# A change to a kernel

A Trainium2 kernel in raw Bass. Each change is traced through the code before it is run; then its result is given, and at the end why.

## The inputs

The reference program's inputs, by name, type and shape:

~~~text
x: float32 [64, 256, 256]
ctx_1024: float32 [64, 77, 256]
L0_xattn_wq: float32 [256, 1024]
L0_xattn_wk: float32 [256, 1024]
L0_xattn_wv: float32 [256, 1024]
L0_xattn_wo: float32 [1024, 256]
L0_xattn_norm_w: float32 [256]
L1_xattn_mq_w: float32 [16, 256, 16]
L1_xattn_mq_b: float32 [16, 16]
L1_xattn_mk_w: float32 [16, 256, 16]
L1_xattn_mk_b: float32 [16, 16]
L1_xattn_mv_w: float32 [16, 256, 16]
L1_xattn_mv_b: float32 [16, 16]
L1_xattn_m_proj_w: float32 [256, 256]
L1_xattn_m_proj_b: float32 [256]
L1_xattn_cq_w: float32 [16, 256, 16]
L1_xattn_cq_b: float32 [16, 16]
L1_xattn_ck_w: float32 [16, 256, 16]
L1_xattn_ck_b: float32 [16, 16]
L1_xattn_cv_w: float32 [16, 256, 16]
L1_xattn_cv_b: float32 [16, 16]
L1_xattn_c_proj_w: float32 [256, 256]
L1_xattn_c_proj_b: float32 [256]
L1_xattn_f_w1: float32 [256, 1024]
L1_xattn_f_b1: float32 [1024]
L1_xattn_f_w2: float32 [1024, 256]
L1_xattn_f_b2: float32 [256]
L1_xattn_ln1_g: float32 [256]
L1_xattn_ln1_b: float32 [256]
L1_xattn_ln2_g: float32 [256]
L1_xattn_ln2_b: float32 [256]
L1_xattn_ln3_g: float32 [256]
L1_xattn_ln3_b: float32 [256]
~~~

## The kernel

This version passes the check below. Parts that the changes do not touch are left out, as marked.

~~~python
from contextlib import ExitStack
import concourse.bass as bass
from concourse import mybir
ALU = mybir.AluOpType
ACT = mybir.ActivationFunctionType
AX_X = mybir.AxisListType.X
AX_XY = mybir.AxisListType.XY
F32 = mybir.dt.float32
F32R = mybir.dt.float32r
BF16 = mybir.dt.bfloat16
P = 128
EPS_RMS = 1e-6
# ... lines 13 to 15 left out
MASKED = -1e30
RINGS = {"bank": 8, "split": 1, "chain": 1, "max": 1, "summed": 1}
FIRST = 24
USES = {
# ... lines 20 to 217 left out
def steps(text):
    order, stages, banks = [], {}, {}
    for word in text.split():
        word, _, taken = word.partition(":")
        step = step_of(word.rstrip("+-"))
# ... lines 223 to 226 left out
def parts_of(text):
    items = []
    for word in text.split():
        word, _, part = word.partition("/")
# ... lines 231 to 237 left out
def tagged(text):
    for word in text.split():
        word, _, taken = word.partition(":")
        word, _, part = word.partition("/")
        name, _, tag = word.partition("@")
# ... lines 243 to 312 left out
def signals(plan):
    given = {r: [] for r in RINGS}
    for key in plan.pe:
        taken = plan.banks[key]
# ... lines 317 to 320 left out
    for step, part, tag in plan.dve:
        uses, key = USES[step[0]], (step, tag)
# ... lines 323 to 332 left out
        for _, _, s in given:
            uses[r][s] += 1
    return uses
class View:
    def __init__(self, of, past):
        self.of, self.past, self.seen = of, past, set()
    def next(self, step):
        self.seen.add(step)
        return self.of[step]
    def source(self, step):
# ... lines 343 to 348 stand in the diff
        opens, closes = opening_steps(plan), closing_steps(plan)
        of = {key: {"place": k, "opens": opens.get(key), "closes": closes.get(key), **{r: [None] * n for r, n in USES[key[0][0]].items()}}
              for k, key in enumerate(plan.steps)}
        for ring, given in signals(plan).items():
            at = [0] * RINGS[ring]
            for key, j, s in given:
                at[s] += 1
                value, total = before[ring][s] + at[s], sum(before[ring]) + sum(at)
                if per_turn is not None:
# ... lines 358 to 363 stand in the diff
            self.views[tag] = View({step: u for (step, t), u in of.items() if t == tag}, older)
    def entry(self, step, tag):
        view = self.views[tag]
        return self.batch[tag], view.next(step), step[0], view
    def pe_steps(self):
        for step, tag in self.plan.pe:
            yield (step, *self.entry(step, tag))
    def act_items(self):
        for step, part, tag in self.plan.act:
            yield (step, part, *self.entry(step, tag))
    def dve_items(self):
        for step, part, tag in self.plan.dve:
# ... lines 376 to 379 left out
def wait(eng, sem, value):
    if not (isinstance(value, int) and value < 1):
        eng.wait_ge(sem, value)
def decoder(nc, x, ctx, w, out):
    NB, T, C = x.shape
    S = ctx.shape[1]
    H = 16
    KT = C // P
    TT = T // P
# ... lines 389 to 399 left out
    with ExitStack() as stack:
        def sb(name, shape, dt=F32):
            return stack.enter_context(nc.sbuf_tensor(name, shape, dt))
        def sem(name):
            return stack.enter_context(nc.semaphore(name))
# ... lines 405 to 408 left out
        def split_pair(names, place):
            for n in names:
                rows, cols = w[n].shape
                wh[n] = place("hi_" + n, [P, rows // P, cols], F32R)
                wl[n] = place("lo_" + n, [P, rows // P, cols], F32R)
        split_pair(split_names, sb)
        keys_of = nc.dram_tensor("keys_of", [M0, P, NB * S], F32, kind="Internal").ap()
        values_of = nc.dram_tensor("values_of", [NB * S, H * D0], F32, kind="Internal").ap()
        cross_keys = nc.dram_tensor("cross_keys", [KT, 2, P, NB * S], F32, kind="Internal").ap()
# ... lines 418 to 424 stand in the diff
        bias_h, minus_bias = sb("bias_h", [P, MF]), sb("minus_bias", [P, MF])
        qbias = sb("qbias", [P, 2, KT])
        kbias = sb("kbias", [P, 2, KT, 2])
        row = sb("row", [P, 3, C])
        head_of32 = sb("head_of32", [P, H], F32R)
        xin = sb("xin", [P, TT, C])
        stats = sb("stats", [P, 3, TT, 6])
        mv = sb("mv", [P, 3, TT, 2])
        q0T = sb("q0T", [P, M0, T])
        k0bd = sb("k0bd", [P, M0, 2, S])
        kcbd = sb("kcbd", [P, KT, 2, S])
        vc = sb("vc", [P, H // 2, 3 * D1])
        x1 = sb("x1", [P, TT, C])
        xr = sb("xr", [P, TT, C])
# ... lines 439 to 453 stand in the diff
        with ExitStack() as early:
            def early_sb(name, shape, dt=F32):
                return early.enter_context(nc.sbuf_tensor(name, shape, dt))
            split_pair(early_names, early_sb)
            cin = early_sb("cin", [P, WINDOWS, C])
            ctT = [(early_sb(f"cTh{i}", [P, KT, GROUP * S], F32R), early_sb(f"cTl{i}", [P, KT, GROUP * S], F32R))
# ... lines 460 to 463 left out
            vcring = early_sb("vcring", [P, VCRING, H // 2, 3 * D1])
        split_pair(late_names, sb)
        xTh, xTl = sb("xTh", [P, KT, T], F32R), sb("xTl", [P, KT, T], F32R)
        v0 = sb("v0", [P, H * D0])
# ... lines 468 to 476 stand in the diff
        def flat(tile):
            return tile[:].rearrange("p k q -> p (k q)")
# ... lines 479 to 484 stand in the diff
        chain = sem("chain")
        x_in, xres_in, c_in = sem("x_in"), sem("xres_in"), sem("c_in")
        x_used, x1_used = sem("x_used"), sem("x1_used")
        batch_in, batch_read = ({n: sem(n + what) for n in BATCH} for what in ("_in", "_read"))
        stored = {n: [sem(f"{n}_stored{i}") for i in range(places)]
                  for n, places in (("k0", KRING), ("kc", KCRING), ("v0", VRING), ("vc", VCRING))}
        stat_ready = [sem(f"stat_ready{i}") for i in range(3)]
        rstd_ready = [sem(f"rstd_ready{i}") for i in range(3)]
        norm_ready = [sem(f"norm_ready{i}") for i in range(3)]
        x1_ready, xr_ready = sem("x1_ready"), sem("xr_ready")
        y_ready, y_stored = sem("y_ready"), sem("y_stored")
        summed_up, rows_in = sem("summed_up"), sem("rows_in")
        w_in = [sem(f"w_in{i}") for i in range(14)]
        w_hi, w_lo = sem("w_hi"), sem("w_lo")
        hidden_spread, value_spread, rows_made = sem("hidden_spread"), sem("value_spread"), sem("rows_made")
        consts_in, consts_made, tables_made = sem("consts_in"), sem("consts_made"), sem("tables_made")
        setup_step = sem("setup_step")
        def bank(s):
            return ps[:, s, :]
        x_v = x.rearrange("b (t p) c -> b p t c", p=P)
        out_v = out.rearrange("b (t p) c -> b p t c", p=P)
# ... lines 506 to 514 stand in the diff
                                                    and WEIGHTS[x[0][1]][2] is None)}
        LO_COUNT = {step[1]: k + 1 for k, step in enumerate(x[0] for x in HEAD.dve if x[0][0] == "w")}
        BIAS = {"mq": 0, "mk": 1, "mv": 2, "cq": 3}
        def staged(i):
            rows, cols = w[WEIGHTS[i][0]].shape
            return WEIGHTS[i][3][:, 0:rows // P * cols].rearrange("p (k n) -> p k n", n=cols)
# ... lines 521 to 530 left out
            run(Counts(TAIL, behind, (NB - 3, NB - 2, NB - 1), past=Counts(LOOP, last_turn, None), past_tags={0: 0, 1: 2}))
        def probs_slot(step, r):
            n = step[0]
            if n == "tr0":
# ... lines 535 to 543 stand in the diff
            if step == ("turn", 0):
                return xTh[:], xTl[:], KT, T
# ... lines 546 to 552 stand in the diff
            return zTh[:, :, ts], zTl[:, :, ts], KT, P
        def tokens(w):
            return min(P, GROUP * S - w * P)
        def windows(j):
# ... lines 557 to 574 left out
        def _(sp):
# ... lines 576 to 581 left out
            def context_windows(g):
# ... lines 583 to 586 left out
                sp.dma_start(cin[0:GROUP * S - full_rows, WINDOWS - 1, :], rows[full_rows:]).then_inc(c_in, 16)
            def load_batch(name, b):
# ... lines 589 to 596 left out
                elif name == "v0":
                    sp.dma_start(v0[0:S, :], batch_at(values_b, b, "a s n -> (a s) n")).then_inc(ready, 16)
# ... lines 599 to 615 left out
            sp.dma_start(row[:, :, :], w["rows"].unsqueeze(0).to_broadcast([P, 3, C])).then_inc(rows_in, 16)
            def run(part):
                for step, b, u, n, c in part.pe_steps():
# ... lines 619 to 639 left out
                    if u["closes"] and more:
                        s, v, _ = u["bank"][-1]
                        sp.wait_ge(full[s], v)
                        sp.sem_inc(batch_read[u["closes"]], 1)
                        load_batch(u["closes"], b + 1)
            def early_step(step, u, n):
                s, v, _ = u["bank"][0]
                if n == "b":
                    after = {"f1": ("wo0", "f1"), "mq": ("cp", "mq")}.get(WEIGHTS[step[1]][0])
                    if after:
                        sp.wait_ge(free[s], v)
                        split_over(after[1])
                        load(after[0])
                elif n == "ct":
                    if step[2] == (WINDOWS - 1) // 2 and step[1] + 1 < GROUPS:
                        sp.wait_ge(full[s], v)
                        context_windows(step[1] + 1)
                elif n == "ka":
                    g, hf, m = step[1:]
                    sp.wait_ge(free[s], v)
# ... lines 660 to 669 left out
                elif n == "va":
                    g, wi, h = step[1:]
                    sp.wait_ge(free[s], v)
# ... lines 673 to 682 left out
                    return tensor[b]
                return tensor[bass.ds(b, 1)].rearrange("a p t c -> (a p) t c")
            orders(sp, run)
            sp.wait_ge(y_stored, 16 * NB + 16)
# ... lines 687 to 693 stand in the diff
            nc.gpsimd.memset(k0bd[:], 0.0).then_inc(consts_made, 1)
# ... lines 695 to 701 stand in the diff
            def inverse_root(stage, ready, ts):
                pool.wait_ge(stat_ready[stage], ready)
                nc.gpsimd.tensor_tensor(rstd[:, stage, ts], veps[:, stage, ts], minus_half[:, ts],
                                        ALU.pow).then_inc(rstd_ready[stage], 1)
            def run(part):
                for step, b, u, n, c in part.pe_steps():
                    if n == "rms":
                        inverse_root(0, b + 1, slice(0, TT))
# ... lines 710 to 712 left out
                    elif n == "norm" and step[1] > 1:
# ... lines 714 to 717 left out
                        nc.gpsimd.tensor_tensor(xr[:, t, :], xs[:, t, :], row[:, k - 1, :], ALU.add).then_inc(xr_ready, 1)
                    elif n == "norm" and step[1] == 1:
# ... lines 720 to 723 left out
                        nc.gpsimd.tensor_tensor(x1[:, t, :], x1[:, t, :], row[:, 0, :], ALU.add).then_inc(x1_ready, 1)
            orders(pool, run)
        @block.scalar
        def _(act):
            def copy(o, i):
                return nc.scalar.copy(o, i)
            def landed(u, j=0):
                s, v, _ = u["bank"][j]
                act.wait_ge(full[s], v)
                return s
            def value_columns(dst, src, s):
                for e in range(2):
                    ins = copy(dst[:, :, 2 * D1 * e:2 * D1 * e + D1],
                               src.rearrange("p (g e d) -> p e g d", e=2, d=D1)[:, e])
                ins.then_inc(free[s], 1)
            def exponential_sums(u, j, w, heads, width, signal=None):
                (s, _, _), (_, _, total) = u["bank"][j], u["max"][j]
# ... lines 741 to 757 stand in the diff
                k = key_count(step) if step[0] == "ka" else value_count(step)
                if k >= places:
                    act.wait_ge(stored[name][k % places], 16 * (k // places))
                return k % places
            def pair_keys(dst, s, width, which):
                for m in range(KT):
                    for e in range(2):
                        ins = nc.scalar.activation(dst[:, m, e, :], bank(s)[:, m * width:(m + 1) * width], ACT.Identity,
                                                   bias=kbias[:, which, m, e:e + 1], scale=parity[:, e:e + 1])
                ins.then_inc(free[s], 1)
            def run(part):
                for step, r, b, u, n, c in part.act_items():
                    if n in ("turn", "pv", "pv0"):
                        hi, _, rows, cols = split_tile(step)
# ... lines 772 to 774 left out
                        copy(hi, bank(s)[:, 0:rows * cols].rearrange("p (a b) -> p a b", b=cols)).then_inc(hi_done, 1)
                    elif n == "q0":
                        s = landed(u)
                        copy(q0T[:, 2 * step[1]:2 * step[1] + 2, :],
                             bank(s).rearrange("p (a b) -> p a b", b=T)).then_inc(free[s], 1)
# ... lines 780 to 787 left out
                    elif n == "ka":
                        s, m = landed(u), step[3]
                        place = ring_free(step)
                        if m < M0:
                            copy(kring[:, place, :], bank(s)[:, 0:HALF]).then_inc(free[s], 1)
                            continue
                        act.wait_ge(tables_made, 1)
                        for e in range(2):
                            ins = nc.scalar.activation(kcring[:, place, e, :], bank(s)[:, 0:HALF], ACT.Identity,
                                                       bias=kbias[:, 1, m - M0, e:e + 1], scale=parity[:, e:e + 1])
                        ins.then_inc(free[s], 1)
                    elif n == "va":
                        s, t, h = landed(u), tokens(step[2]), step[3]
                        place = ring_free(step)
                        if h < 2:
                            copy(vring[0:t, place, :], bank(s)[0:t, :]).then_inc(free[s], 1)
                        else:
                            value_columns(vcring[0:t, place, :, :], bank(s)[0:t, 0:C], s)
                    elif n == "v1":
                        s = landed(u)
                        value_columns(v1[:, :, :, :].rearrange("p t g d -> p (t g) d"), bank(s), s)
# ... lines 809 to 825 stand in the diff
                        copy(dst[:, :, :, t * P:(t + 1) * P],
                             bank(s)[0:S, :].rearrange("p (a e q) -> p a e q", a=2, e=2)).then_inc(free[s], 1)
                    elif n == "sk2":
                        s = landed(u, r)
                        nc.scalar.activation(probs_slot(step, r)[0:S], bank(s)[0:S, :], ACT.Exp).then_inc(free[s], 1)
                    elif n in ("skA", "skB"):
                        s = landed(u, r)
                        nc.scalar.activation(probs_slot(step, r), bank(s), ACT.Exp).then_inc(free[s], 1)
                    elif n == "w":
# ... lines 835 to 837 left out
                        src = staged(i)
                        for k in pieces(i):
                            if g is None:
                                ins = nc.scalar.copy(wh[name][:, k, :], src[:, k, :])
                            else:
                                ins = nc.scalar.activation(wh[name][:, k, :], src[:, k, :], ACT.Copy,
                                                           scale=gain[:, g, k.start:k.stop])
                        ins.then_inc(w_hi, 1)
                    elif n == "q1":
                        s = landed(u)
# ... lines 848 to 854 stand in the diff
                        if isinstance(b, int) and b == 0:
                            act.wait_ge(tables_made, 2)
                        pair_keys(k1bd, landed(u), T, 0)
                if part.settle:
                    for s, v in part.taken_by(CARRIED_SUMS):
                        act.wait_ge(free[s], v)
            act.wait_ge(consts_in, 16 * 4)
            act.wait_ge(consts_made, 9)
# ... lines 863 to 865 left out
        def _(dve):
# ... lines 867 to 871 left out
            def small_tables():
# ... lines 873 to 879 left out
                dve.sem_inc(tables_made, 1)
# ... lines 881 to 884 left out
            def shifted_tables():
# ... lines 886 to 888 left out
                dve.sem_inc(tables_made, 1)
            def split_low(i):
                n, g, _, _ = WEIGHTS[i]
                src = staged(i)
                dve.wait_ge(w_hi, HI_COUNT[i])
                for k in pieces(i):
                    scale = 1.0 if g is None else gain[:, g, k.start:k.stop]
# ... lines 896 to 898 left out
            def add_product(u, i):
                n, _, shifted, _ = WEIGHTS[i]
                (s, v, _), = u["bank"]
                dve.wait_ge(full[s], v)
                if shifted is None:
# ... lines 904 to 906 left out
                    dve.sem_inc(free[s], 1)
                    dve.sem_inc(rows_made, 1)
# ... lines 909 to 911 left out
                dve.sem_inc(free[s], 1)
                if n == "f1":
# ... lines 914 to 916 left out
                    dve.sem_inc(hidden_spread, 1)
                if n == "mv":
# ... lines 919 to 922 left out
                    dve.sem_inc(value_spread, 1)
            for bank_free in free:
                dve.sem_inc(bank_free, FIRST)
            dve.wait_ge(consts_in, 16 * 4)
            dve.wait_ge(consts_made, 9)
            def link(u, j, ins):
                _, v, _ = u["chain"][j]
                ins.then_inc(chain, 1)
                dve.wait_ge(chain, v)
            def statistics(u, src, stage, eps, tiles=range(TT)):
# ... lines 933 to 935 left out
                dve.sem_inc(aggregating, 1)
# ... lines 937 to 948 left out
            def normalise(src, stage, value, dst, tiles=range(TT)):
                dve.wait_ge(rstd_ready[stage], value)
                for t in tiles:
                    if stage == 0:
                        ins = nc.vector.tensor_scalar(dst[:, t, :], src[:, t, :], rstd[:, 0, t:t + 1], None, ALU.mult)
                    else:
                        ins = nc.vector.tensor_scalar(dst[:, t, :], src[:, t, :], mv[:, stage, t, 0:1],
                                                      rstd[:, stage, t:t + 1], ALU.subtract, ALU.mult)
                ins.then_inc(norm_ready[stage], 1)
            def low_part(u, j, hi, lo, a, b, rows=P):
                (s, _, _), (_, _, n) = u["bank"][j], u["split"][j]
                dve.wait_ge(hi_done, n)
                src = bank(s)[0:rows, 0:a * b].rearrange("p (a b) -> p a b", b=b)
                nc.vector.tensor_tensor(lo, src, hi, ALU.subtract).then_inc(free[s], 1)
            def maxima(u, j, dst, heads, width):
                s, v, _ = u["bank"][j]
# ... lines 965 to 970 stand in the diff
                if k >= places:
                    dve.wait_ge(stored[name][k % places], 16 * (k // places))
                return k % places
            def run(part):
                for step, r, b, u, n, c in part.dve_items():
# ... lines 976 to 981 left out
                    elif n == "ct":
# ... lines 983 to 990 left out
                        ins.then_inc(free[s], 1)
                    elif n == "ka":
                        m = step[3]
                        (s, v, _), = u["bank"]
                        dve.wait_ge(full[s], v)
                        place = ring_free(step)
                        if m < M0:
                            nc.vector.tensor_copy(kring[:, place, :], bank(s)[:, 0:HALF]).then_inc(free[s], 1)
# ... lines 999 to 1002 left out
                        ins.then_inc(free[s], 1)
                    elif n == "va":
                        t, h = tokens(step[2]), step[3]
                        (s, v, _), = u["bank"]
                        dve.wait_ge(full[s], v)
                        place = ring_free(step)
                        nc.vector.tensor_copy(vring[0:t, place, :], bank(s)[0:t, :]).then_inc(free[s], 1)
# ... lines 1010 to 1012 left out
                    elif n == "stat":
                        k, t = step[1:]
                        (s, v, _), = c.of[("wo", t) if k == 1 else ("proj", k - 1, t)]["bank"]
                        dve.wait_ge(free[s], v)
# ... lines 1017 to 1024 left out
                    elif n in ("turn", "pv", "pv0"):
                        hi, lo, rows, cols = split_tile(step)
                        if step == ("turn", 0):
                            dve.wait_ge(hi_done, u["split"][0][2])
                            dve.sem_inc(x_used, 1)
                        low_part(u, 0, hi.bitcast(F32), lo, rows, cols)
                    elif n == "qs0":
                        t, g = step[1:]
                        hs = slice(4 * g, 4 * g + 4)
                        if r == 0:
                            maxima(u, 0, negmax[0][:, t, hs], 4, S)
                            continue
                        s = u["bank"][0][0]
                        dve.wait_ge(summed_up, u["summed"][0][2])
                        link(u, 0, nc.vector.reciprocal(over[:, t, hs], sums[0][:, t, hs]))
                        nc.vector.tensor_tensor(rows_of_four(t, g).rearrange("p (h k) -> p h k", h=4),
                                                bank(s)[:, 0:4 * S].rearrange("p (h k) -> p h k", h=4),
# ... lines 1042 to 1057 stand in the diff
                    elif n == "wo":
                        (s, v, _), = u["bank"]
                        t = step[1]
                        dve.wait_ge(full[s], v)
                        dve.wait_ge(xres_in, b * 16 + 16)
                        nc.vector.tensor_tensor(x1[:, t, :], bank(s)[:, 0:C], x1[:, t, :],
                                                ALU.add).then_inc(free[s], 1)
                    elif n == "proj":
                        k, t = step[1:]
                        (s, v, _), = u["bank"]
                        dve.wait_ge(full[s], v)
# ... lines 1069 to 1074 left out
                        nc.vector.tensor_tensor(xs[:, t, :], bank(s)[:, 0:C], (x1 if k == 1 else xr)[:, t, :],
                                                ALU.add).then_inc(free[s], 1)
                        if k == 1 and ("proj", 1, 1 - t) in c.seen:
                            for tile in range(TT):
                                (s, v, _), = c.of[("proj", 1, tile)]["bank"]
                                dve.wait_ge(free[s], v)
                            dve.sem_inc(x1_used, 1)
                    elif n == "h":
                        (s, v, _), = u["bank"]
                        dve.wait_ge(full[s], v)
# ... lines 1085 to 1098 left out
                        ins.then_inc(free[s], 1)
                    elif n == "f2":
                        (s, v, _), = u["bank"]
                        t = step[1]
                        dve.wait_ge(full[s], v)
                        dve.wait_ge(xr_ready, b * 4 + 3 + t)
                        nc.vector.tensor_tensor(y[:, t, :], bank(s)[:, 0:C], xr[:, t, :],
                                                ALU.add).then_inc(y_ready, 1)
                        dve.wait_ge(y_ready, b * 2 + t + 1)
                        dve.sem_inc(free[s], 1)
            dve.sem_inc(y_stored, 16)
            orders(dve, run)
        @block.tensor
        def _(pe):
            for bank_full in full:
                pe.sem_inc(bank_full, FIRST)
            pe.wait_ge(consts_made, 9)
            for _ in range(10):
                pe.wait_ge(consts_made, 9)
            def take_bank(u, j=0):
                s, v, _ = u["bank"][j]
# ... lines 1120 to 1133 stand in the diff
                s = take_bank(u)
                n, _, shifted, _ = WEIGHTS[i]
                src = staged(i)
                pe.wait_ge(w_in[i], 16)
                if shifted is not None:
                    pe.wait_ge(consts_in, 16 * 4)
                    for m in range(src.shape[2] // P):
                        for k in range(KT):
                            ins = pe.matmul(bank(s)[:, m:m + 1], src[:, k, m * P:(m + 1) * P], shift[:, shifted, k:k + 1],
                                            start=(k == 0), stop=(k == KT - 1))
                else:
                    e = ("mp", "cp", "f2").index(n)
                    pe.wait_ge(hidden_spread if n == "f2" else value_spread, 1)
# ... lines 1147 to 1149 left out
                ins.then_inc(full[s], 1)
# ... lines 1151 to 1161 left out
            def columns_product(u, name, m0, th, tl):
# ... lines 1163 to 1168 left out
                ins.then_inc(full[s], 1)
            def rows_product(u, name, tiles, th, tl):
                s = take_bank(u)
                for i, t in enumerate(tiles):
                    ts = slice(t * P, (t + 1) * P)
                    for k in range(KT):
                        ins = three(bank(s)[:, i * C:(i + 1) * C], th[:, k, ts], tl[:, k, ts],
                                    wh[name][:, k, :], wl[name][:, k, :], k == 0, k == KT - 1)
                ins.then_inc(full[s], 1)
            def tail_product(u, name, th, tl, t):
# ... lines 1179 to 1183 left out
                ins.then_inc(full[s], 1)
            def run(part):
                for step, b, u, n, c in part.pe_steps():
# ... lines 1187 to 1190 left out
                    elif n == "turn":
# ... lines 1192 to 1196 left out
                        else:
                            t = step[2]
                            place, count = norm_place(g, b, t)
                            pe.wait_ge(norm_ready[place], count)
                            ins = turn_tiles(s, z1 if g == 1 else z, range(t, t + 1))
                        ins.then_inc(full[s], 1)
                    elif n == "ct":
# ... lines 1204 to 1212 left out
                        ins.then_inc(full[s], 1)
                    elif n == "ka":
# ... lines 1215 to 1224 left out
                        ins.then_inc(full[s], 1)
                    elif n == "va":
                        g, wi, h = step[1:]
                        name, cols = ("wv0", slice(512 * h, 512 * h + 512)) if h < 2 else ("cv", slice(0, C))
# ... lines 1229 to 1236 left out
                        ins.then_inc(full[s], 1)
# ... lines 1238 to 1242 left out
                    elif n == "qs0":
# ... lines 1244 to 1246 left out
                        for j in range(2):
                            m = 2 * g + j
                            ins = pe.matmul(bank(s)[:, j * 2 * S:(j + 1) * 2 * S], q0T[:, m, t * P:(t + 1) * P],
                                            k0bd[:, m, :, :], start=True, stop=True)
                        ins.then_inc(full[s], 1)
                    elif n == "qs2":
                        t = step[1]
                        landed(c, u, step)
                        for m in range(KT):
# ... lines 1256 to 1262 stand in the diff
                    elif n in ("qsA", "qsB"):
                        landed(c, u, step)
                        for m in range(KT) if n == "qsA" else step[1:2]:
                            for r in range(4):
# ... lines 1267 to 1282 stand in the diff
                        for t in range(TT):
                            ins = pe.transpose(bank(s)[:, t * P:(t + 1) * P], mparts[:, t, :, :, :]
                                               .rearrange("p g a h -> p (g a h)").bitcast(F32), ident[:])
                        ins.then_inc(full[s], 1)
                    elif n == "tr0":
# ... lines 1288 to 1290 left out
                        for j in range(4):
                            ins = pe.transpose(bank(s)[0:S, j * P:(j + 1) * P], rows_of_four(t, g)[:, j * S:(j + 1) * S],
                                               ident[:])
                        ins.then_inc(full[s], 1)
                    elif n == "sk2":
                        m = step[1]
                        landed(c, u, step)
                        for e in range(2):
                            for r in range(4):
# ... lines 1300 to 1310 stand in the diff
                    elif n in ("skA", "skB"):
                        landed(c, u, step)
                        ks, qs, ms = (slice(0, P), slice(0, T), step[1:2]) if n == "skA" else (slice(P, T), slice(P, T), range(KT))
                        heads = [(m, e) for m in ms for e in range(2)]
                        cols = 512 // len(heads)
# ... lines 1316 to 1333 stand in the diff
                    elif n == "pv0":
                        i = step[1]
                        s = take_bank(u)
                        landed(c, u, step)
                        for j in range(2):
                            for e in range(2):
                                h = 4 * i + 2 * j + e
                                ins = pe.matmul(bank(s)[D0 * e:D0 * e + D0, j * T:(j + 1) * T], v0[0:S, D0 * h:D0 * h + D0],
                                                probs_slot(("tr0", 0, i), e)[0:S, j * T:(j + 1) * T], start=True, stop=True)
                        ins.then_inc(full[s], 1)
                    elif n == "pv":
# ... lines 1345 to 1347 left out
                        for e in range(2):
                            for r in range(4):
# ... lines 1350 to 1357 left out
                                ins = pe.matmul(bank(s)[rows, 0:T], lhs, p, start=(e == 0), stop=(k == 2 and e == 1),
                                                skip_group_check=True)
# ... lines 1360 to 1366 left out
                        ins.then_inc(full[s], 1)
# ... lines 1368 to 1372 left out
                    elif n == "q1":
                        landed(c, u, step)
                        if step[1] == 1:
                            columns_product(u, "mq", 0, z1Th, z1Tl)
                        else:
                            columns_product(u, "cq", 0, zTh, zTl)
# ... lines 1379 to 1381 left out
                    elif n == "v1":
                        landed(c, u, step)
                        rows_product(u, "mv", range(TT), z1Th, z1Tl)
# ... lines 1385 to 1391 stand in the diff
                    elif n == "f2":
                        landed(c, u, step)
                        tail_product(u, "f2", hTh, hTl, step[1])
                if part.settle:
                    for s, v in part.taken_by([step for step, _ in CARRIED]):
                        pe.wait_ge(free[s], v)
            orders(pe, run)
def kernel(**inputs):
# ... lines 1400 to 1403 left out
    heads = lambda a: np.ascontiguousarray(a.transpose(1, 0, 2).reshape(a.shape[1], -1))
    cols = lambda *vs: np.ascontiguousarray(
# ... lines 1406 to 1427 left out
~~~

## The check

Each version is built for the chip and then run in the instruction-level simulator with its race detector on. The run must end, and the outputs must be finite and agree with the reference within bounds. A version can fail by a data race, a semaphore race, a deadlock, NaN or inf, wrong values, a read of memory that it has not written, or a refusal by the build. The simulator fills memory that was never written with NaN and refuses most reads of bytes that still belong to an earlier tile.

## Change 1, to the kernel above

~~~diff
--- before.py
+++ after.py
@@ -343,6 +343,21 @@
         if step in self.of:
             return self.of[step]
         return self.past.of.get(step) if self.past else None
+FREED_BY_DVE = ("turn", "pv", "pv0", "ct", "qs0", "wo", "proj", "f2", "h")
+def freeing_places(plan):
+    places = {}
+    for engine, items in (("act", plan.act), ("dve", plan.dve)):
+        for k, (step, part, tag) in enumerate(items):
+            if (step[0] in FREED_BY_DVE) == (engine == "dve"):
+                places[(step, tag), 0 if engine == "dve" or part == "" else part] = (engine, k)
+    return places
+def latest(found):
+    last = {}
+    for current, u in found:
+        for (s, v, _), (engine, k) in zip(u["bank"], u["freed"]):
+            if engine not in last or (current, k) > last[engine][0]:
+                last[engine] = ((current, k), s, v)
+    return [(s, v) for _, s, v in last.values()]
 class Counts:
     def __init__(self, plan, before, batch, per_turn=None, turn=0, past=None, past_tags=None, settle=False):
         self.plan, self.batch, self.settle = plan, batch, settle
@@ -358,6 +373,10 @@
                     value = turn * per_turn[ring][s] + value
                     total = turn * sum(per_turn[ring]) + total
                 of[key][ring][j] = (s, value, total)
+        places = freeing_places(plan)
+        for key, u in of.items():
+            if "bank" in u:
+                u["freed"] = [places.get((key, j)) for j in range(len(u["bank"]))]
         self.views = {}
         for tag in {key[1] for key in plan.steps}:
             older = past.views[past_tags[tag]] if past and tag in past_tags else None
@@ -418,7 +437,8 @@
         cross_values = nc.dram_tensor("cross_values", [NB * S, H // 2 * 3 * D1], F32, kind="Internal").ap()
         ident = sb("ident", [P, P])
         identb = sb("identb", [P, P], BF16)
-        causal = sb("causal", [P, P], BF16)
+        before = sb("before", [P, T], BF16)
+        causal = before[:, T - P:T]
         small = sb("small", [P, 18])
         parity, minus_half, msq = small[:, 0:2], small[:, 2:4], small[:, 4:6]
         veps, rstd = (small[:, a:a + 6].rearrange("p (s t) -> p s t", t=TT) for a in (6, 12))
@@ -439,15 +459,14 @@
         xs = sb("xs", [P, TT, C])
         z = sb("z", [P, TT, C])
         z1 = sb("z1", [P, TT, C])
-        q1T = sb("q1T", [P, KT, T])
+        q1T = [sb("q1T0", [P, KT, T])]
         k1bd = sb("k1bd", [P, KT, 2, T])
         v1 = sb("v1", [P, TT, H // 2, 3 * D1])
         y = xr
-        negmax = [sb(f"negmax{i}", [P, TT, H]) for i in range(2)]
-        sums = [sb(f"sums{i}", [P, TT, H]) for i in range(2)]
-        logs = sb("logs", [P, TT, H])
+        negmax = [sb(f"negmax{i}", [P, TT, H]) for i in range(3)]
+        sums = [sb(f"sums{i}", [P, TT, H]) for i in range(3)]
+        logs = [sb(f"logs{i}", [P, TT, H]) for i in range(2)]
         mparts = sb("mparts", [P, TT, 4, 2, H], F32R)
-        maxT = sb("maxT", [P, T], F32R)
         over = sb("over", [P, TT, H])
         probs0 = sb("probs0", [P, 4, 512])
         probs1 = sb("probs1", [P, 8, 512])
@@ -468,9 +487,12 @@
         coTh, coTl = sb("coTh", [P, M0, T], F32R), sb("coTl", [P, M0, T], F32R)
         zTh, zTl = sb("zTh", [P, KT, T], F32R), sb("zTl", [P, KT, T], F32R)
         z1Th, z1Tl = sb("z1Th", [P, KT, T], F32R), sb("z1Tl", [P, KT, T], F32R)
-        rows0 = sb("rows0", [P, 2, 4 * S])
+        q1T += [sb("q1T1", [P, KT, T])]
+        maxT = [sb(f"maxT{i}", [P, T], F32R) for i in range(2)]
+        aTh, aTl = sb("aTh", [P, KT, T], F32R), sb("aTl", [P, KT, T], F32R)
+        rows0 = [sb(f"rows0_{i}", [P, 2, 4 * S]) for i in range(TT)]
         hTh, hTl = coTh, coTl
-        tables = logs[:, :, :].rearrange("p t h -> p (t h)")
+        tables = logs[1][:, :, :].rearrange("p t h -> p (t h)")
         gain = tables[:, 0:4 * KT].rearrange("p (g k) -> p g k", k=KT)
         shift = tables[:, 4 * KT:7 * KT].rearrange("p (g k) -> p g k", k=KT)
         bias = tables[:, 7 * KT:13 * KT].rearrange("p (g k) -> p g k", k=KT)
@@ -479,6 +501,7 @@
         full = [sem(f"full{i}") for i in range(RINGS["bank"])]
         free = [sem(f"free{i}") for i in range(RINGS["bank"])]
         maxed = sem("maxed")
+        scored = sem("scored")
         hi_done = sem("hi_done")
         logged, m_ready = [sem(f"logged{i}") for i in range(3)], [sem(f"m_ready{i}") for i in range(3)]
         aggregating = sem("aggregating")
@@ -506,9 +529,9 @@
         half = [probs1[:, 4 * i:4 * i + 4, :].rearrange("p a b -> p (a b)") for i in range(2)]
         pair = [k1bd[:, m].rearrange("p a b -> p (a b)") for m in range(2)]
         WEIGHTS = [("wk0", None, None, flat(q0T)), ("ck", None, None, pair[0]), ("wv0", None, None, flat(probs0)),
-                   ("cv", None, None, pair[1]), ("wq0", 0, None, half[0]), ("f1", 3, 2, half[1]), ("mq", 1, 0, flat(q1T)),
+                   ("cv", None, None, pair[1]), ("wq0", 0, None, half[0]), ("f1", 3, 2, half[1]), ("mq", 1, 0, flat(q1T[0])),
                    ("mk", 1, 0, flat(z1)), ("mv", 1, 0, flat(x1)), ("mp", None, None, pair[0]), ("cq", 2, 1, pair[1]),
-                   ("cp", None, None, flat(q1T)), ("f2", None, None, half[0]), ("wo0", None, None, half[1])]
+                   ("cp", None, None, flat(q1T[0])), ("f2", None, None, half[0]), ("wo0", None, None, half[1])]
         NUMBER = {n: i for i, (n, _, _, _) in enumerate(WEIGHTS)}
         HI_COUNT = {step[1]: k + 1 for k, step in enumerate(x[0] for x in HEAD.act if x[0][0] == "w")}
         ROW_COUNT = {n: k + 1 for k, n in enumerate(WEIGHTS[x[0][1]][0] for x in HEAD.dve if x[0][0] == "b"
@@ -535,9 +558,7 @@
                 return probs0[:, 2 * r + step[2] % 2, :]
             return probs1[:, (4 if n == "skB" or n == "sk2" and step[1] == 0 else 0) + r, :]
         def rows_of_four(t, g):
-            if t == 0:
-                return rows0[:, g % 2, :]
-            return q0T[:, 2 * g:2 * g + 2, :].rearrange("p a q -> p (a q)")[:, 0:4 * S]
+            return rows0[t][:, g % 2, :]
         def norm_place(k, b, t):
             return (2, b * 2 + t + 1) if k == 1 else (1, b * 4 + 2 * k - 4 + t + 1)
         def split_tile(step):
@@ -546,7 +567,7 @@
             if step[0] == "pv0":
                 return coTh[:, 2 * step[1]:2 * step[1] + 2, :], coTl[:, 2 * step[1]:2 * step[1] + 2, :], 2, T
             if step[0] == "pv":
-                return zTh[:, step[2]:step[2] + 1, :], zTl[:, step[2]:step[2] + 1, :], 1, T
+                return aTh[:, step[2]:step[2] + 1, :], aTl[:, step[2]:step[2] + 1, :], 1, T
             ts = slice(step[2] * P, step[2] * P + P)
             if step[1] == 1:
                 return z1Th[:, :, ts], z1Tl[:, :, ts], KT, P
@@ -687,7 +708,7 @@
         @block.gpsimd
         def _(pool):
             nc.gpsimd.memset(ident[:], 0.0).then_inc(consts_made, 1)
-            nc.gpsimd.memset(causal[:], 0.0).then_inc(consts_made, 1)
+            nc.gpsimd.memset(before[:], 0.0).then_inc(consts_made, 1)
             nc.gpsimd.memset(minus_half[:], -0.5).then_inc(consts_made, 1)
             nc.gpsimd.memset(vcring[:], 0.0).then_inc(consts_made, 1)
             nc.gpsimd.memset(v1[:], 0.0).then_inc(consts_made, 1)
@@ -695,7 +716,7 @@
             pool.wait_ge(consts_made, 6)
             nc.gpsimd.affine_select(out=ident[:], in_=ident[:], compare_op=ALU.not_equal, fill=1.0, base=0,
                                     pattern=[[-1, P]], channel_multiplier=1).then_inc(consts_made, 1)
-            nc.gpsimd.affine_select(out=causal[:], in_=causal[:], compare_op=ALU.is_ge, fill=MASKED, base=0,
+            nc.gpsimd.affine_select(out=causal, in_=causal, compare_op=ALU.is_ge, fill=MASKED, base=0,
                                     pattern=[[-1, P]], channel_multiplier=1).then_inc(consts_made, 1)
             pool.wait_ge(consts_made, 8)
             nc.gpsimd.tensor_copy(identb[:], ident[:]).then_inc(consts_made, 1)
@@ -741,17 +762,12 @@
                 act.wait_ge(maxed, total)
                 for i, (t, h) in enumerate(heads):
                     scores = bank(s)[:, i * width:(i + 1) * width]
-                    ins = nc.scalar.activation(scores, scores, ACT.Exp, bias=negmax[w][:, t, h:h + 1],
+                    ins = nc.scalar.activation(scores, scores, ACT.Exp, bias=negmax[w][:, t, h:h + 1], scale=-1.0 if w == 1 else 1.0,
                                                accum_out=sums[w][:, t, h:h + 1])
                 ins.then_inc(signal or free[s], 1)
             def summed(c, reader):
                 found = [(st in c.of, c.source(st)) for st in LOOP_ORDER if st[0] in SUMMED[reader[1]]]
-                taken = [u for _, u in sorted((x for x in found if x[1]), key=lambda x: (x[0], x[1]["place"]))]
-                last = {}
-                for of in taken:
-                    for s, v, _ in of["bank"]:
-                        last[s] = v
-                for s, v in last.items():
+                for s, v in latest([x for x in found if x[1]]):
                     act.wait_ge(free[s], v)
             def ring_free(step):
                 name, places = made(step)
@@ -809,17 +825,17 @@
                     elif n == "qs0":
                         exponential_sums(u, 0, 0, [(step[1], 4 * step[2] + j) for j in range(4)], S, summed_up)
                     elif n == "qs2":
-                        exponential_sums(u, r, 1, [(step[1], 8 * m + 2 * r + e) for m in range(KT) for e in range(2)], S)
+                        exponential_sums(u, r, 2, [(step[1], 8 * m + 2 * r + e) for m in range(KT) for e in range(2)], S)
                     elif n == "qsA":
                         exponential_sums(u, r, 1, [(0, 8 * m + 2 * r + e) for m in range(KT) for e in range(2)], P)
                     elif n == "qsB":
                         exponential_sums(u, r, 1, [(1, 8 * step[1] + 2 * r + e) for e in range(2)], T)
                     elif n == "ln":
                         summed(c, step)
-                        nc.scalar.activation(logs[:], sums[1][:], ACT.Ln).then_inc(logged[step[1]], 1)
+                        nc.scalar.activation(logs[step[1] - 1][:], sums[step[1]][:], ACT.Ln).then_inc(logged[step[1]], 1)
                     elif n == "mt":
                         s = landed(u)
-                        copy(maxT[:], bank(s)[:, 0:T]).then_inc(free[s], 1)
+                        copy(maxT[step[1] - 1][:], bank(s)[:, 0:T]).then_inc(free[s], 1)
                     elif n == "tr0":
                         s, (t, g) = landed(u), step[1:]
                         dst = probs0[0:S, g % 2::2, :].rearrange("p e (a q) -> p a e q", q=T)
@@ -848,7 +864,7 @@
                         if isinstance(b, int) and b == 0:
                             act.wait_ge(tables_made, 2)
                         for m in range(KT):
-                            ins = nc.scalar.activation(q1T[:, m, :], bank(s)[:, m * T:(m + 1) * T], ACT.Identity,
+                            ins = nc.scalar.activation(q1T[step[1] - 1][:, m, :], bank(s)[:, m * T:(m + 1) * T], ACT.Identity,
                                                        bias=qbias[:, step[1] - 1, m:m + 1], scale=float(D1) ** -0.5)
                         ins.then_inc(free[s], 1)
                     elif n == "k1":
@@ -965,6 +981,16 @@
                 dve.wait_ge(full[s], v)
                 nc.vector.tensor_reduce(dst, bank(s)[:, 0:heads * width].rearrange("p (h k) -> p h k", h=heads),
                                         AX_X, ALU.max, negate=True).then_inc(maxed, 1)
+            def masked_maxima(u, j, t, heads, width):
+                s, v, _ = u["bank"][j]
+                dve.wait_ge(full[s], v)
+                dve.sem_inc(scored, 1)
+                for i, h in enumerate(heads):
+                    scores = bank(s)[:, i * width:(i + 1) * width]
+                    ins = nc.vector.tensor_tensor_reduce(out=scores, in0=scores, in1=before[:, T - width:T], scale=-1.0,
+                                                         scalar=-2.0 * MASKED, op0=ALU.add, op1=ALU.min,
+                                                         accum_out=negmax[1][:, t, h:h + 1])
+                ins.then_inc(maxed, 1)
             def ring_free(step):
                 name, places = made(step)
                 k = key_count(step) if step[0] == "ka" else value_count(step)
@@ -1042,16 +1068,16 @@
                                                 over[:, t, hs].unsqueeze(2).to_broadcast([P, 4, S]),
                                                 ALU.mult).then_inc(free[s], 1)
                     elif n == "qs2":
-                        maxima(u, r, negmax[1][:, step[1], :].rearrange("p (m r e) -> p r m e", m=KT, e=2)[:, r], 4, S)
+                        maxima(u, r, negmax[2][:, step[1], :].rearrange("p (m r e) -> p r m e", m=KT, e=2)[:, r], 4, S)
                     elif n == "qsA":
-                        maxima(u, r, negmax[1][:, 0, :].rearrange("p (m r e) -> p r m e", m=KT, e=2)[:, r], 4, P)
+                        masked_maxima(u, r, 0, [8 * m + 2 * r + e for m in range(KT) for e in range(2)], P)
                     elif n == "qsB":
-                        m = step[1]
-                        maxima(u, r, negmax[1][:, 1, 8 * m + 2 * r:8 * m + 2 * r + 2], 2, T)
+                        masked_maxima(u, r, 1, [8 * step[1] + 2 * r + e for e in range(2)], T)
                     elif n == "ln":
                         dve.wait_ge(logged[step[1]], b + 1)
-                        link(u, 0, nc.vector.tensor_tensor(negmax[1][:], negmax[1][:], logs[:], ALU.subtract))
-                        src = negmax[1][:, :, :].unsqueeze(2).to_broadcast([P, TT, 4, H])
+                        link(u, 0, nc.vector.tensor_tensor(negmax[step[1]][:], negmax[step[1]][:], logs[step[1] - 1][:],
+                                                                 ALU.subtract))
+                        src = negmax[step[1]][:, :, :].unsqueeze(2).to_broadcast([P, TT, 4, H])
                         link(u, 1, nc.vector.tensor_copy(mparts[:, :, :, 0, :], src))
                         nc.vector.tensor_tensor(mparts[:, :, :, 1, :], src, mparts[:, :, :, 0, :].bitcast(F32),
                                                 ALU.subtract).then_inc(m_ready[step[1]], 1)
@@ -1120,14 +1146,9 @@
                 wait(pe, free[s], v - 1)
                 return s
             def landed(c, u, reader):
-                last = {}
                 found = [(st in c.of, c.source(st)) for st in sources(reader)]
-                for _, taken in sorted((x for x in found if x[1]), key=lambda x: (x[0], x[1]["place"])):
-                    for s, v, _ in taken["bank"]:
-                        last[s] = v
-                for s, v in last.items():
-                    if s not in [x[0] for x in u["bank"][:1]]:
-                        pe.wait_ge(free[s], v)
+                for s, v in latest([x for x in found if x[1]]):
+                    pe.wait_ge(free[s], v)
             def have(n):
                 pe.wait_ge(w_lo, LO_COUNT[NUMBER[n]])
             def bias_product(u, i):
@@ -1256,7 +1277,7 @@
                             for r in range(4):
                                 s = take_bank(u, r) if m == 0 else u["bank"][r][0]
                                 rs = slice(32 * r, 32 * r + 32)
-                                ins = pe.matmul(bank(s)[:, m * 2 * S:(m + 1) * 2 * S], q1T[rs, m, t * P:(t + 1) * P],
+                                ins = pe.matmul(bank(s)[:, m * 2 * S:(m + 1) * 2 * S], q1T[1][rs, m, t * P:(t + 1) * P],
                                                 kcbd[rs, m, :, :], start=True, stop=True)
                                 if m == KT - 1:
                                     ins.then_inc(full[s], 1)
@@ -1267,16 +1288,13 @@
                                 s = take_bank(u, r) if n == "qsB" or m == 0 else u["bank"][r][0]
                                 rs = slice(32 * r, 32 * r + 32)
                                 if n == "qsA":
-                                    pe.matmul(bank(s)[:, m * 2 * P:(m + 1) * 2 * P], q1T[rs, m, 0:P], k1bd[rs, m, :, 0:P],
-                                              start=(m == 0), stop=False, skip_group_check=True)
+                                    ins = pe.matmul(bank(s)[:, m * 2 * P:(m + 1) * 2 * P], q1T[0][rs, m, 0:P], k1bd[rs, m, :, 0:P],
+                                                    start=(m == 0), stop=(m == KT - 1), skip_group_check=True)
                                 else:
-                                    pe.matmul(bank(s), q1T[rs, m, P:2 * P], k1bd[rs, m, :, :], start=True,
-                                              stop=False, skip_group_check=True)
-                        for s, _, _ in u["bank"]:
-                            heads = 4 if n == "qsA" else 2
-                            diagonal = bank(s).rearrange("p (h k) -> p h k", h=heads)[:, :, 512 // heads - P:]
-                            pe.matmul(diagonal, identb[:], causal[:].unsqueeze(1).to_broadcast([P, heads, P]),
-                                      start=False, stop=True, skip_group_check=True).then_inc(full[s], 1)
+                                    ins = pe.matmul(bank(s), q1T[0][rs, m, P:2 * P], k1bd[rs, m, :, :], start=True,
+                                                    stop=True, skip_group_check=True)
+                                if n == "qsB" or m == KT - 1:
+                                    ins.then_inc(full[s], 1)
                     elif n == "mt":
                         s = take_bank(u)
                         pe.wait_ge(m_ready[step[1]], b + 1)
@@ -1300,11 +1318,11 @@
                                 s, rs = take_bank(u, r) if e == 0 else u["bank"][r][0], slice(32 * r, 32 * r + 32)
                                 h = 8 * m + 2 * r + e
                                 pe.matmul(bank(s)[0:S, e * T:(e + 1) * T], head_of32[rs, h:h + 1].to_broadcast([32, S]),
-                                          maxT[rs, :], start=(e == 0), stop=False, skip_group_check=True)
+                                          maxT[1][rs, :], start=(e == 0), stop=False, skip_group_check=True)
                         for e in range(2):
                             for r in range(4):
                                 s, rs = u["bank"][r][0], slice(32 * r, 32 * r + 32)
-                                ins = pe.matmul(bank(s)[0:S, e * T:(e + 1) * T], kcbd[rs, m, e, :], q1T[rs, m, :], start=False,
+                                ins = pe.matmul(bank(s)[0:S, e * T:(e + 1) * T], kcbd[rs, m, e, :], q1T[1][rs, m, :], start=False,
                                                 stop=(e == 1), skip_group_check=True)
                                 if e == 1:
                                     ins.then_inc(full[s], 1)
@@ -1316,18 +1334,18 @@
                         for r in range(4):
                             s = take_bank(u, r)
                             diagonal = bank(s).rearrange("p (h q) -> p h q", q=cols)[:, :, 0:P]
-                            pe.matmul(diagonal, causal[:], identb[:].unsqueeze(1).to_broadcast([P, len(heads), P]),
+                            pe.matmul(diagonal, causal, identb[:].unsqueeze(1).to_broadcast([P, len(heads), P]),
                                       start=True, stop=False, skip_group_check=True)
                         for j, (m, e) in enumerate(heads):
                             for r in range(4):
                                 s, rs = u["bank"][r][0], slice(32 * r, 32 * r + 32)
                                 h = 8 * m + 2 * r + e
                                 pe.matmul(bank(s)[:, j * cols:(j + 1) * cols], head_of32[rs, h:h + 1].to_broadcast([32, P]),
-                                          maxT[rs, qs], start=False, stop=False, skip_group_check=True)
+                                          maxT[0][rs, qs], start=False, stop=False, skip_group_check=True)
                         for j, (m, e) in enumerate(heads):
                             for r in range(4):
                                 s, rs = u["bank"][r][0], slice(32 * r, 32 * r + 32)
-                                ins = pe.matmul(bank(s)[:, j * cols:(j + 1) * cols], k1bd[rs, m, e, ks], q1T[rs, m, qs], start=False,
+                                ins = pe.matmul(bank(s)[:, j * cols:(j + 1) * cols], k1bd[rs, m, e, ks], q1T[0][rs, m, qs], start=False,
                                                 stop=(j == len(heads) - 1), skip_group_check=True)
                                 if j == len(heads) - 1:
                                     ins.then_inc(full[s], 1)
@@ -1385,7 +1403,7 @@
                     elif n == "proj":
                         k, t = step[1:]
                         landed(c, u, step)
-                        rows_product(u, "mp" if k == 1 else "cp", range(t, t + 1), zTh, zTl)
+                        rows_product(u, "mp" if k == 1 else "cp", range(t, t + 1), aTh, aTl)
                     elif n == "h":
                         landed(c, u, step)
                         columns_product(u, "f1", 2 * step[1], zTh, zTl)
~~~

### Trace

1. Inventory in diff order.
- `freeing_places`, `latest`, `u["freed"]`: which engine and queue place frees each bank.
- `before` [P, T] bf16, with `causal` its last 128 columns.
- `q1T` becomes two tiles, `negmax` and `sums` three, `logs` two; `maxT` becomes two and moves later; `aTh`/`aTl` are new; `rows0` becomes two.
- `tables` sits on `logs[1]`; semaphore `scored` is new; staging uses `q1T[0]`.
- `rows_of_four` leaves `q0T`; `pv` splits into `aTh`/`aTl`.
- Pool fills `before`; exp takes `scale=-1.0` for `w == 1`; `summed` and `landed` use `latest`.
- `masked_maxima` is new; PE drops the mask matmuls in qsA/qsB; readers are renamed.

2. Does `freeing_places` name the true freeing engine? `turn`, `pv` and `pv0` free through `low_part` on DVE. `qs0` has two DVE items; key index 0 is overwritten by the later one, and the r=1 branch is the one with `then_inc(free[s], 1)`. `wo`, `proj`, `f2`, `h` and `ct` free on DVE. `q0`, `q1`, `k1`, `v1`, `mt`, `tr0`, the other scores and the sk steps free on ACT, indexed by part. A `ka` or `va` freed by DVE gets None, and so does `b`; unpacking None in `latest` would fail. That needs such a step to be a source. `sources` is not printed, but those results go out through DRAM rings or the `tables_made`, `rows_made`, `hidden_spread` and `value_spread` semaphores, so the printed flow gives no reason for it.

3. Is one wait per engine enough? Suppose sources on ACT at places 10, 14 and 20: only the free of place 20 is waited on. The Trainium skill describes the ScalarE and VectorE queues as strict FIFO with engine-attached updates firing on completion, so the two earlier writes are finished as well. For hi/lo pairs, `dve.wait_ge(hi_done, n)` precedes the DVE subtract, so the DVE free also covers ACT's hi copy. The DVE release in `f2`, a sequencer increment, follows `dve.wait_ge(y_ready, ...)`. Past items sort as (False, k) below (True, k), so the later turn wins.

4. `landed` loses its exclusion of the reader's own first bank. Could that block? A source's v precedes the reader's claim on that bank, and `wait(pe, free[s], v - 1)` demands at least as much. The added wait is redundant.

5. The matmul part of qsA with KT=2: for m=0, r=0..3 write columns 0:256 of four banks with start; m=1 writes 256:512 without it. The start cleared the bits of the whole bank, so m=1 overwrites. Row strips 32r go to different banks. `if n == "qsB" or m == KT - 1` gives one `full` increment per bank, replacing the one on the removed diagonal matmul. In qsB each r writes 512 columns and increments once. Counts match.

6. Mask values. `before` is zeroed over 256 columns, then `affine_select` sets MASKED where p - col < 0 in the last 128. qsA uses `before[:, 128:256]`, the triangle; qsB uses all 256, so keys 0..127 stay open and the last block is triangular. Output is -(s + mask), and `min` from `-2.0 * MASKED` = 2e30 yields -max. Exp computes exp(-1·(-(s+mask)) - max) = exp(s + mask - max). A masked entry gives exp(about -1e30) = 0. Signs agree with the negated maxima that `ln` consumes.

7. Head indices: qsA slice i is (m, e), heads 8m + 2r + e, for r=1: 2, 3, 10, 11. The ACT list for qsA is identical. qsB, m=1, r=3: heads 14, 15 on both sides.

8. Legality and ordering of the in-place DVE op: one PSUM input, one SBUF bf16 input, fp32 output to PSUM; that fits the one-PSUM-input and 4-byte-write rules. The instruction writes the exact elements it reads, and a PSUM operand excludes the two-port modes. `maxed` is raised once, on the last slice, and ACT waits `act.wait_ge(maxed, total)` before touching the bank. The DVE then works on another bank. The count per part is still one.

9. `scored` is raised and nobody waits on it, so it can neither block nor race. It orders nothing either, and nothing needs it given `full` and `maxed`.

10. Setup: `causal` is now an AP, and every `causal[:]` shown was changed. `consts_made` still receives one increment per fill, with waits at 6, 8 and 9 intact.

11. `tables` aliases `logs[1]`, 26 of 32 columns used with KT=2. It is overwritten by ln 2 only. ln 1 used to overwrite the same bytes sooner, so the first overwrite now comes later in the ln sequence.

12. `rows_of_four(1, g)` now has two slots where `q0T` gave one per g. Could DVE write (1, 2) while PE still transposes (1, 0)? DVE reaches that write after `full` for qs0(1, 2); safe if PE issues tr0(1, 0) before qs0(1, 2). t=0 already lived with `g % 2`, and probs0 is itself two-slotted by `g % 2` for both t. The plan text is not printed, so strict symmetry of t=1 stays unconfirmed.

13. Late tiles reuse bytes of the early block: `q1T1`, `maxT`, `aTh`, `rows0`. Each is wholly written before its reads: q1 writes both m, mt writes T columns, pv writes per m. Possible overlap with `vcring` stores still in flight cannot be placed, as early sizes are missing. Space growth is about 2 KiB for q1T, 1 KiB for maxT, 4 KiB for aT, plus a rows0 tile, mostly where early bytes are released; the total cannot be formed.

14. Renamed readers: qsA, qsB, skA, skB use `q1T[0]`, `maxT[0]`; qs2, sk2 use `[1]`; the writer uses `step[1] - 1`. Both proj steps read `aTh`, while h and cq keep `zTh`, still written by the turns. Consistent.

15. Weighing: no certain fault appears. A data race through the `rows0` slots or the late tiles is the main possible failure, then space. The riskiest new access is ACT's exp over scores that DVE rewrote in place, closed by `act.wait_ge(maxed, total)`. The forecast is a pass.

Verdict before the run: it passes the check (chance of passing: 70 in 100).

### Result

The version passed the check.

## Why change 1 passed

A near version failed with a data race:

~~~text
RaceCondition: Single-core race (core 0)
WRITE(small) without proper synchronization with prior op WRITE(small) which is DVE instruction #318, but this WRITE is only synchronized with DVE instructions through #317.
Prior Instruction I-3426 : DVE TensorCopy wait:S[full1]>=67 out=[dt.float32@small_set+2:[[18, 128], [1, 1]]] in=[dt.float32@small_set+4:[[18, 128], [1, 1]]] 
Current Instruction I-3430 : DVE TensorCopy wait:S[full0]>=67 out=[dt.float32@small_set+2:[[18, 128], [1, 1]]] in=[dt.float32@small_set+4:[[18, 128], [1, 1]]] 
~~~

From that version to this one:

~~~diff
--- before.py
+++ after.py
@@ -502,4 +502,5 @@
         free = [sem(f"free{i}") for i in range(RINGS["bank"])]
         maxed = sem("maxed")
+        scored = sem("scored")
         hi_done = sem("hi_done")
         logged, m_ready = [sem(f"logged{i}") for i in range(3)], [sem(f"m_ready{i}") for i in range(3)]
@@ -984,5 +985,5 @@
                 s, v, _ = u["bank"][j]
                 dve.wait_ge(full[s], v)
-                nc.vector.tensor_copy(minus_half[:, 0:1], msq[:, 0:1])
+                dve.sem_inc(scored, 1)
                 for i, h in enumerate(heads):
                     scores = bank(s)[:, i * width:(i + 1) * width]
~~~

The place that could most easily have broken is the head of `masked_maxima`, which runs for each bank of qsA and qsB. Here its extra line is `dve.sem_inc(scored, 1)`: it raises a semaphore that no printed line waits on and writes no tile.

In the near version that place holds `nc.vector.tensor_copy(minus_half[:, 0:1], msq[:, 0:1])`. By `small[:, 2:4], small[:, 4:6]` this writes column 2 and reads column 4, which are the message's `small_set+2` and `small_set+4`. Every call writes the same column, with no increment and no DVE wait on the previous copy. I-3426 waits on `full1` and I-3430 on `full0`; those order the PE before each copy, not one copy after the other. The checker finds the second synchronized only through #317, while the first is #318.

The rule comes from the message: two DVE writes to the same bytes need a completion wait or an explicit drain, and queue order does not count. Within one call the reductions that remain write separate score slices and separate `negmax[1]` columns; the last carries `maxed`, for which ACT waits with `act.wait_ge(maxed, total)`.

The trace in hindsight. The forecast was right. Step 9 decides it: `scored` is raised, never waited on, and touches no memory. Step 8 closes the handover of the rewritten scores to ACT through `maxed`, though it does not state that successive slices write disjoint bytes.

Recounted: 26 of 32 table columns, heads 2, 3, 10, 11 and 14, 15, and 2, 1 and 4 KiB of growth agree with the code.

Steps 2, 12 and 13 rested on left-out lines (`sources`, the plan, the early sizes). The pass settles those doubts for the simulator: no None was unpacked, and neither the `rows0` slots nor the late tiles raced. On a chip, not run.

To carry over. When a line is added to a routine that repeats on one VectorE queue, check whether it writes a fixed address each time; the checker wants a completion wait or an explicit drain between two such writes, while a bare semaphore increment writes no tile.
